# A change to a kernel

A Trainium2 kernel in raw Bass. Each change is traced through the code before it is run; then its result is given, and at the end why.

## The inputs

From the reference program:

~~~python
kernel_name = 'mk_adj_resnorm_d4_adj_r2_b1f5b5'
~~~

The reference program's inputs, by name, type and shape:

~~~text
x: float32 [128, 128, 128]
adj: float32 [128, 128, 128]
nodemask: float32 [128, 128]
L0_gnn_W: float32 [128, 128]
L0_gnn_bias: float32 [128]
L0_gnn_prelu_a: float32 []
L1_gnn_weight: float32 [128, 128]
L1_gnn_bias: float32 [128]
L2_gnn_weight: float32 [5, 128, 128]
L2_gnn_w_ih: float32 [384, 128]
L2_gnn_w_hh: float32 [384, 128]
L2_gnn_b_ih: float32 [384]
L2_gnn_b_hh: float32 [384]
L3_gnn_W1: float32 [5, 128, 256]
L3_gnn_b1: float32 [5, 256]
L3_gnn_W2: float32 [5, 256, 128]
L3_gnn_b2: float32 [5, 128]
L3_gnn_fusion_w: float32 [5]
~~~

## The kernel

This version passes the check below. Parts that the changes do not touch are left out, as marked.

~~~python
from contextlib import ExitStack
import concourse.bass as bass
from concourse import mybir
ALU = mybir.AluOpType
ACT = mybir.ActivationFunctionType
F32 = mybir.dt.float32
BF16 = mybir.dt.bfloat16
F16 = mybir.dt.float16
AX_X = mybir.AxisListType.X
P = 128
EPS = 1e-5
RUNS = [[(0, 25)], [(0, 9)], [(0, 1), (9, 6)], [(6, 3), (12, 3)], [(3, 3), (9, 3)]]
SIZES = [sum(n for _, n in runs) for runs in RUNS]
OFFS = [sum(SIZES[:g]) for g in range(len(SIZES))]
SLOTS = sum(SIZES)
NODES = SIZES[0]
NG = len(RUNS)
SQ = [n * n for n in SIZES]
SQ_OFFS = [sum(SQ[:g]) for g in range(NG)]
def graph_stack_kernel(nc, x, adj, nodemask, w0, bias0, prelu_a, w1, bias1, gw, w_ih, w_hh,
                       b_ih, b_hh, l3_w1, l3_b1, l3_w2, l3_b2, fusion_w, out):
    B, N, D = x.shape
    L = gw.shape[0]
    G4 = 4
    STEPS_A = B // G4
    STREAMS = 4
    ROUNDS = B // (STREAMS * G4)
    GROUPS = B // G4
    ITEMS = GROUPS * L
    TURN = STREAMS * L
    EARLY, LAST_LAG = 13, 22
    ALONE, PIECES = 8, 5
    SLOTS_A = PIECES * (STEPS_A + 4 - ALONE)
    assert SLOTS_A == (ROUNDS - 1) * TURN
    REST = 6
    GC = 16
    STEPS_C = B // GC
    PAIRS = GC // 2
    QUADS = GC // G4
    QN = G4 * NODES
    ROWS_LO = 32
    ADDED = SLOTS - NODES
    GATE = 3 * D
    HC = l3_w1.shape[2] // P
    CS = GC * SLOTS
    SMALL = 6 + NG + NG * HC
    assert N == P and D == P
    an_dram = nc.dram_tensor("an_dram", (B, sum(SQ)), F32, kind="Internal").ap()
# ... lines 49 to 52 left out
    with ctx:
        def sem(name):
            return ctx.enter_context(nc.semaphore(name))
        def sb(name, shape, dt=F32, scope=ctx):
            return scope.enter_context(nc.sbuf_tensor(name, shape, dt))
# ... lines 58 to 72 left out
        eps = sb("eps", [P, GC])
        minus = sb("minus", [P, GC])
        twice_s = sb("twice_s", [P, 1])
        twice_b = sb("twice_b", [P, 1])
# ... lines 77 to 83 left out
        psum = ctx.enter_context(nc.psum_tensor("psum", [P, 8 * 512], F32))
# ... lines 85 to 87 left out
        ADJR = [sb(f"adjr{p}", [P, G4 * N]) for p in range(2)]
        shared = sb("shared", [P, SHARED])
        used = [0]
        def part(shape, dt=F32):
            w = shape[1] * (2 if dt == F16 else 4) // 4
            used[0] += w
            assert used[0] <= SHARED
            return shared[0:shape[0], used[0] - w:used[0]].bitcast(dt)
        HXP = [part([P, 2 * G4 * D], F16) for p in range(2)]
        HTP = [part([P, 2 * G4 * N], F16) for p in range(2)]
        A16 = [part([P, G4 * N], F16) for s in range(STREAMS)]
        HT = [part([P, G4 * N]) for s in range(STREAMS)]
        PT_HI = [part([P, G4 * N], F16) for p in range(2)]
        PT_LO = [part([P, G4 * N], F16) for p in range(2)]
        RT_AT = used[0]
        RT = [part([P, G4 * N]) for p in range(2)]
        ZW = [part([P, G4 * N]) for p in range(2)]
        ZH = [part([P, G4 * N]) for p in range(2)]
        HNP = [part([P, 2 * G4 * D], F16) for p in range(2)]
        HT_HI, HT_LO = [t[:, 0:G4 * N] for t in HTP], [t[:, G4 * N:2 * G4 * N] for t in HTP]
        FTP = [part([P, 2 * G4 * N], F16) for p in range(2)]
        FNP = [part([P, 2 * G4 * D], F16) for p in range(2)] + HXP
        X_OF = [HXP[0], HXP[1], HNP[0], HNP[1]]
        prep0 = RT_AT
        used[0] = 0
        XQ = [part([P, QUADS * D]) for i in range(2)]
        SP_T = part([P, CS])
        STQ = part([P, QUADS * 6])
        MVQ = part([P, QUADS * 2])
        VEQ = part([P, QUADS])
        RSQ = part([P, QUADS])
        OT = part([P, GC * NODES])
        OA = part([P, GC * ADDED])
        HID = [part([P, CS]) for c in range(HC)]
        TT = part([P, CS])
        TN = part([P, PAIRS * P])
# ... lines 124 to 127 left out
        def pieces(t, at=0):
            at = [at]
            def piece(width, rows=P):
                at[0] += width
                return t[0:rows, at[0] - width:at[0]]
            return piece
# ... lines 134 to 142 left out
        w_max, w_min, w_abs = prep(2 * 3 + L), prep(2 * 3 + L), prep(2 * 3 + L)
        w_top, top_all, top_bc = prep(1), prep(1, rows=1), prep(1)
        bound, scale_x, scale_h = prep(3), prep(3), prep(3)
        fw, fmx, fsum = prep(NG), prep(1), prep(1)
        rest = prep(1)
        prep = pieces(v1)
        adj25 = prep(NODES * NODES)
        deg, deg0, dinv = prep(SLOTS), prep(SLOTS), prep(SLOTS)
        cmp_a = v2[:, 0:sum(SQ)]
        tile = pieces(m2)
        ADJ = [tile(G4 * N) for i in range(4)]
        X0 = [tile(G4 * D) for i in range(4)]
        YT0 = tile(G4 * N)
        WS0 = [tile(G4 * D) for i in range(2)]
        tile = pieces(n2)
        ADJT = [tile(G4 * N) for i in range(4)]
        X1 = [tile(G4 * D) for i in range(4)]
        YT1 = tile(G4 * N)
        WS1 = [tile(G4 * D) for i in range(2)]
        bias_kn = [tile(G4 * D // 2).bitcast(BF16)[0:BIAS_K, :] for i in range(2)]
        ones_k = tile(P // 2).bitcast(BF16)[0:BIAS_K, :]
        tile = pieces(X3[1])
        ST0, ST1 = tile(G4 * 6), tile(G4 * 6)
        MV0, MV1 = [tile(G4 * 2) for i in range(2)], [tile(G4 * 2) for i in range(2)]
        NM1 = [tile(G4) for i in range(2)]
        VE0, VE1 = tile(G4), tile(G4)
        RS0, RS1 = [tile(G4) for i in range(2)], [tile(G4) for i in range(2)]
        assert QUADS * D == G4 * D and N == D
        YB = [sb(f"yb{s}", [P, G4 * D]) for s in range(STREAMS)]
        STB = [sb(f"stb{s}", [P, G4 * 6]) for s in range(STREAMS)]
        MVB = [sb(f"mvb{s}", [P, G4 * 2]) for s in range(STREAMS)]
        VEB = [sb(f"veb{s}", [P, G4]) for s in range(STREAMS)]
        RSB = [sb(f"rsb{s}", [P, G4]) for s in range(STREAMS)]
        NMB = [sb(f"nmb{s}", [P, G4]) for s in range(STREAMS)]
        w_ld_tr = sem("w_ld_tr")
        w_ld_raw = sem("w_ld_raw")
        w_ld_a25 = sem("w_ld_a25")
        w_ld_fw = sem("w_ld_fw")
        w_ld_w0, w_ld_w1 = sem("w_ld_w0"), sem("w_ld_w1")
        w_ld_bias = sem("w_ld_bias")
        w_ld_v = sem("w_ld_v")
        w_bias_hi = sem("w_bias_hi")
        w_bias = sem("w_bias")
        w_ident = sem("w_ident")
        w_consts = sem("w_consts")
        w_twice = sem("w_twice")
        w_tr = sem("w_tr")
        w_sc, w_topp = sem("w_sc"), sem("w_topp")
        w_ev = sem("w_ev")
        w_prod = sem("w_prod")
        w_hi = sem("w_hi")
        w_lo = sem("w_lo")
        w_v = sem("w_v")
        w_exp = sem("w_exp")
        l3_v = sem("l3_v")
        l3_pow = sem("l3_pow")
        an_st = sem("an_st")
        m2_zero = sem("m2_zero")
        n2_zero = sem("n2_zero")
        l3_ld = sem("l3_ld")
        a_ld = [sem(f"a_ld{i}") for i in range(4)]
        a_tadj = sem("a_tadj")
        a_adjT = sem("a_adjT")
        a_y0, a_yT0, a_z0 = sem("a_y0"), sem("a_yT0"), sem("a_z0")
        a_y1, a_yT1, a_z1 = sem("a_y1"), sem("a_yT1"), sem("a_z1")
        a_up, a_xu, a_w0 = sem("a_up"), sem("a_xu"), sem("a_w0")
        a_w1 = sem("a_w1")
        a_bs0, a_mv0, a_ve0, a_rs0 = sem("a_bs0"), sem("a_mv0"), sem("a_ve0"), sem("a_rs0")
        a_bs1, a_mv1, a_ve1, a_rs1 = sem("a_bs1"), sem("a_mv1"), sem("a_ve1"), sem("a_rs1")
        a_nmn, a_nm1 = sem("a_nmn"), sem("a_nm1")
        a_x1, a_x2 = sem("a_x1"), sem("a_x2")
        b_lda = [sem(f"b_lda{p}") for p in range(2)]
        b_tr = [sem(f"b_tr{p}") for p in range(2)]
        b_a16, b_sxh, b_sxl, b_h0 = sem("b_a16"), sem("b_sxh"), sem("b_sxl"), sem("b_h0")
        b_hth, b_htl = sem("b_hth"), sem("b_htl")
        b_at, b_ph, b_pl = sem("b_at"), sem("b_ph"), sem("b_pl")
        b_R, b_hn, b_I, b_Z = sem("b_R"), sem("b_hn"), sem("b_I"), sem("b_Z")
        b_r, b_z, b_t1, b_t2, b_n = sem("b_r"), sem("b_z"), sem("b_t1"), sem("b_t2"), sem("b_n")
        b_zh, b_q, b_h = sem("b_zh"), sem("b_q"), sem("b_h")
        b_fh, b_fl, b_ye, b_ym, b_y = sem("b_fh"), sem("b_fl"), sem("b_ye"), sem("b_ym"), sem("b_y")
        b_tf = [sem(f"b_tf{p}") for p in range(2)]
        b_bs, b_mv, b_ve, b_rs, b_nm = sem("b_bs"), sem("b_mv"), sem("b_ve"), sem("b_rs"), sem("b_nm")
        b_nmn, b_x3, b_x3h = sem("b_nmn"), sem("b_x3"), sem("b_x3h")
        c_ldx = [sem(f"c_ldx{i}") for i in range(4)]
        c_s, c_st = sem("c_s"), sem("c_st")
        c_h = [sem(f"c_h{c}") for c in range(HC)]
        c_rh = [sem(f"c_rh{c}") for c in range(HC)]
        c_t, c_tt, c_tts, c_n, c_tn = sem("c_t"), sem("c_tt"), sem("c_tts"), sem("c_n"), sem("c_tn")
        c_o, c_ro, c_add, c_f = sem("c_o"), sem("c_ro"), sem("c_add"), sem("c_f")
        c_xq, c_bsq, c_mvq, c_veq, c_rsq, c_yq = (sem("c_xq"), sem("c_bsq"), sem("c_mvq"), sem("c_veq"),
                                                  sem("c_rsq"), sem("c_yq"))
        b_out = sem("b_out")
        c_outq = [sem(f"c_outq{i}") for i in range(2)]
        block = ctx.enter_context(nc.Block())
        def run_a(eng, role, after):
            for k in range(ALONE):
                role(k, k % 4, lambda lag: 0 <= k - lag < STEPS_A)
                after(k)
        def piece_of(t):
            if not 0 <= t < SLOTS_A:
                return None
            k = ALONE + t // PIECES
            return t % PIECES, k, k % 4, lambda lag: 0 <= k - lag < STEPS_A
        def item(j, it):
            at = it + j // TURN
            if isinstance(at, int) and not 0 <= at < ROUNDS:
                return None
            return j % TURN // STREAMS, j % STREAMS, at
        def run_b(slot):
            def body(it, slots):
                for j in slots:
                    slot(lambda lag: item(j - lag, it), it * TURN + j)
            body(0, range(-EARLY, TURN))
            for it in range(1, ROUNDS - 1):
                body(it, range(TURN))
            body(ROUNDS - 1, range(TURN + 4))
        def nth(x):
            l, s, it = x
            return it * TURN + (l * STREAMS + s + 1)
        def gth(x):
            l, s, it = x
            return it * STREAMS + (s + 1)
        def late(x):
            l, s, it = x
            return it * (TURN - STREAMS) + ((l - 1) * STREAMS + s + 1)
        def turned(x):
            l, s, it = x
            return it * (16 * TURN // 2) + 16 * (l * STREAMS // 2 + s // 2 + 1)
        def turned_last(x):
            l, s, it = x
            return it * (16 * STREAMS // 2) + 16 * (s // 2 + 1)
        def reach(eng, signal, value):
            if not (isinstance(value, int) and value <= 0):
                eng.wait_ge(signal, value)
        def halves(t):
            w = G4 * D
            return t[:, 0:w], t[:, w:2 * w]
        def of_group(t, x):
            l, s, it = x
            return t[:, bass.ds(it * (STREAMS * G4 * D) + s * G4 * D, G4 * D)]
        def a_bank(part, k):
            return bank[5] if part == 1 else bank[7] if part == 0 and k == ALONE else bank[4]
        N_B, I_B, P_B, R_B, Z_B, C_B = bank[0], bank[1], bank[2], bank[3], bank[6], bank[7]
        def run_c(step, slot=None):
            def rest(k):
                first = TURN + 4 + k * REST
                for j in range(first, min(first + REST, TURN + LAST_LAG)):
                    slot(lambda lag: item(j - lag, ROUNDS - 1), (ROUNDS - 1) * TURN + j)
            for k in range(STEPS_C + 2):
                has = lambda lag: 0 <= k - lag < STEPS_C
                if slot is None:
                    step(k, has)
                else:
                    step(k, has, rest)
        def wait_apart(eng, signal, value):
            eng.wait_ge(w_ident, 2)
            eng.wait_ge(signal, value)
        def slots(t, g):
            return t.rearrange("p (s c) -> p s c", c=SLOTS)[:, :, OFFS[g]:OFFS[g] + SIZES[g]]
        def slots2(lo, g):
            two = psum[:, lo * 512:(lo + 2) * 512].rearrange("p (b x) -> p b x", b=2)[:, :, 0:GC // 2 * SLOTS]
            return two.rearrange("p b (s c) -> p b s c", c=SLOTS)[:, :, :, OFFS[g]:OFFS[g] + SIZES[g]]
        def by_group(lo, g):
            second = 0 < g < NG - 1
            c = GC * (OFFS[g] - NODES) if second else GC * NODES if g else 0
            return bank[lo + second][:, c:c + GC * SIZES[g]]
        def grp(t, g):
            return t[:, GC * OFFS[g]:GC * (OFFS[g] + SIZES[g])]
        def per_graph(ap, g):
            return ap.rearrange("p (s n) -> p s n", n=SIZES[g])
        def cols(t, i):
            return t[:, i * P:(i + 1) * P]
        def v4(t):
            return t.rearrange("p (s d) -> p s d", s=G4)
        @block.sync
        def _(sp):
            def load_a(k):
                if k >= 4:
                    sp.wait_ge(a_xu, k - 3)
                m = k % 4
                sp.dma_start(v4(ADJ[m][:, :]), adj_nm[:, k * G4:(k + 1) * G4, :]).then_inc(a_ld[m], 16)
                sp.dma_start(v4(X0[m][:, :]), x_nm[:, k * G4:(k + 1) * G4, :]).then_inc(a_ld[m], 16)
# ... lines 325 to 345 left out
            def load_b(s, it):
                q = it * STREAMS + s
                sp.dma_start(v4(ADJR[s % 2][:, :]), adj_nm[:, bass.ds(q * G4, G4), :]).then_inc(b_lda[s % 2], 16)
            for k in range(4, ALONE - 2):
                load_a(k)
            for s in range(2):
                load_b(s, 0)
            for k in range(ALONE - 2, ALONE):
                load_a(k)
            sp.dma_start(adj25[:, :].rearrange("s (i j) -> s i j", i=NODES),
                         adj[:, 0:NODES, 0:NODES]).then_inc(w_ld_a25, 16)
            for k in range(ALONE, ALONE + 2):
                load_a(k)
            n2v = n2[:, :].rearrange("p (q c) -> p q c", c=2 * SLOTS)
# ... lines 360 to 374 left out
            def load_blocks(t):
                if t == AN_AT:
                    sp.wait_ge(l3_v, L3_AN)
                    sp.dma_start(an_dram, anT[:, :]).then_inc(an_st, 16)
                if t == M2_LOAD:
                    sp.wait_ge(an_st, 16)
                    sp.wait_ge(m2_zero, ZERO_PARTS)
                if t == N2_LOAD:
                    sp.wait_ge(n2_zero, ZERO_PARTS)
                if M2_LOAD <= t:
                    for dst, src in in_m2[(t - M2_LOAD) * M2_PER:(t - M2_LOAD + 1) * M2_PER]:
                        sp.dma_start(dst, src).then_inc(l3_ld, 16)
                if N2_LOAD <= t:
                    for dst, src in in_n2[(t - N2_LOAD) * N2_PER:(t - N2_LOAD + 1) * N2_PER]:
                        sp.dma_start(dst, src).then_inc(l3_ld, 16)
            def blocks(t):
                return t[:, :].rearrange("p (g c) -> p g c", c=P)
# ... lines 392 to 394 left out
            def load_v(i):
                g = i // 2
                if i == 0:
                    sp.wait_ge(l3_v, L3_AN)
                if i % 2 == 0:
                    sp.dma_start(v1[:, g * HC * P:(g + 1) * HC * P], l3_w1[g]).then_inc(w_ld_v, 16)
                else:
                    sp.dma_start(v2[:, g * HC * P:(g + 1) * HC * P].rearrange("p (c d) -> p c d", c=HC),
                                 l3_w2[g].rearrange("(c p) d -> p c d", p=P)).then_inc(w_ld_v, 16)
            def load_c(k, some=range(G4)):
                sp.wait_ge(b_x3, (k + 1) * GC // G4)
                sp.wait_ge(b_x3h, (k + 1) * GC // G4)
                xv = x2[0:NODES, k * GC * D:(k + 1) * GC * D].rearrange("p (q t d) -> p q t d", t=G4, d=D)
                for t in some:
                    sp.dma_start(X3Q[k % 4][t * NODES:(t + 1) * NODES, :].rearrange("p (q d) -> p q d", d=D),
                                 xv[:, :, t, :]).then_inc(c_ldx[k % 4], 16)
            def store_rest(it):
                x = (L - 1, STREAMS - 1, it)
                sp.wait_ge(b_x3, gth(x))
                sp.wait_ge(b_x3h, gth(x))
                g0, g1 = it * STREAMS * G4, (it + 1) * STREAMS * G4
                for lo, hi in ((ROWS_LO, N), (NODES, ROWS_LO)):
                    sp.dma_start(out_nm[lo:hi, g0:g1, :],
                                 x2[lo:hi, g0 * D:g1 * D].rearrange("p (g d) -> p g d", d=D)).then_inc(b_out, 16)
# ... lines 419 to 462 left out
            def store_q(k):
                sp.wait_ge(c_yq, k + 1)
                for t in range(G4):
                    sp.dma_start(out_nm[0:NODES, k * GC + t:(k + 1) * GC:G4, :],
                                 XQ[k % 2][t * NODES:(t + 1) * NODES, :].rearrange("p (q d) -> p q d", d=D))\
                      .then_inc(c_outq[k % 2], 16)
# ... lines 469 to 481 left out
        def _(pool):
# ... lines 483 to 487 left out
            nc.gpsimd.memset(eps[:, :], EPS).then_inc(w_consts, 1)
            nc.gpsimd.memset(minus[:, :], -1.0).then_inc(w_consts, 1)
            nc.gpsimd.memset(ones_row[:, :], 1.0).then_inc(w_consts, 1)
            nc.gpsimd.memset(ones_k, 1.0 / BIAS_ROWS).then_inc(w_consts, 1)
            nc.gpsimd.memset(twice_s[:, :], 1.0 + EPS).then_inc(w_twice, 1)
            nc.gpsimd.memset(twice_b[:, :], EPS * EPS).then_inc(w_twice, 1)
            pool.wait_ge(w_twice, 2)
            nc.gpsimd.memset(twice_s[0:NODES, :], 1.0).then_inc(w_twice, 1)
            nc.gpsimd.memset(twice_b[0:NODES, :], EPS).then_inc(w_twice, 1)
            def rstd(mv, ve, rs, n, s_mv, at, s_ve, s_rs):
                pool.wait_ge(s_mv, at)
                nc.gpsimd.tensor_tensor(ve[:, :], mv.rearrange("p (s t) -> p s t", t=2)[:, :, 1],
                                        eps[:, 0:n], ALU.add).then_inc(s_ve, 1)
                pool.wait_ge(s_ve, at)
                nc.gpsimd.tensor_tensor(rs, ve[:, :], half[:, 0:n], ALU.pow).then_inc(s_rs, 1)
            def second_scale(k, p):
                rstd(MV1[p][:, :], VE1, RS1[p][:, :], G4, a_mv1, k - 3, a_ve1, a_rs1)
                nc.gpsimd.tensor_tensor(NM1[p][:, :], MV1[p][:, 0:2 * G4:2], minus[:, 0:G4], ALU.mult)\
                  .then_inc(a_nmn, 1)
                pool.wait_ge(a_rs1, k - 3)
                pool.wait_ge(a_nmn, k - 3)
                nc.gpsimd.tensor_tensor(NM1[p][:, :], NM1[p][:, :], RS1[p][:, :], ALU.mult)\
                  .then_inc(a_nm1, 1)
            def first_scale(k, p):
                rstd(MV0[p][:, :], VE0, RS0[p][:, :], G4, a_mv0, k - 1, a_ve0, a_rs0)
            def apply_x1(k, m, p):
                pool.wait_ge(a_rs0, k - 1)
                for i in range(G4):
                    last = nc.gpsimd.tensor_scalar(cols(X1[(m - 2) % 4], i), cols(WS0[p], i),
                                                   MV0[p][:, 2 * i:2 * i + 1], RS0[p][:, i:i + 1],
                                                   ALU.subtract, ALU.mult)
                last.then_inc(a_x1, 1)
            def step_a(k, m, has):
                p = m % 2
                if has(2):
                    first_scale(k, p)
                    apply_x1(k, m, p)
                if has(4):
                    second_scale(k, p)
            run_a(pool, step_a, lambda k: None)
            def piece_a(part, k, m, has):
                p = m % 2
                if part == 0 and has(4):
                    second_scale(k, p)
                if part == 1 and has(2):
                    first_scale(k, p)
                if part == 2 and has(2):
                    apply_x1(k, m, p)
            def degrees(t):
                i = t // PIECES * 2 + t % PIECES - 3 - 2 * POW_AT
                if t % PIECES >= 3 and 0 <= i < L3_POWS:
                    if i == 0:
                        pool.wait_ge(l3_v, L3_DEG)
                    c0, c1 = i * 4, min(i * 4 + 4, SLOTS)
                    nc.gpsimd.tensor_tensor(dinv[:, c0:c1], deg[:, c0:c1], half[:, 0:c1 - c0], ALU.pow)\
                      .then_inc(l3_pow, 1)
            def zeros(t):
                w = B * SLOTS // ZERO_PARTS
                if 0 <= t - ZERO_M2 < ZERO_POOL:
                    part = t - ZERO_M2
                    if part == 0:
                        pool.wait_ge(a_x1, STEPS_A)
                    nc.gpsimd.memset(m2[:, part * w:(part + 1) * w], 0.0).then_inc(m2_zero, 1)
                if 0 <= t - ZERO_N2 < ZERO_POOL:
                    part = t - ZERO_N2
                    if part == 0:
                        pool.wait_ge(a_x2, STEPS_A)
                    nc.gpsimd.memset(n2[:, part * w:(part + 1) * w], 0.0).then_inc(n2_zero, 1)
            def slot_b(at, t):
                x = at(0)
                if x and x[0] > 0:
                    l, s, it = x
# ... lines 560 to 608 left out
                if x and x[0] == L - 1:
# ... lines 610 to 619 left out
                    pool.wait_ge(b_nmn, gth(x))
                    nc.gpsimd.tensor_tensor(NMB[s][:, :], NMB[s][:, :], minus[:, 0:G4], ALU.mult).then_inc(b_nm, 1)
            run_b(slot_b)
            def step_c(k, has, rest):
                if has(2):
                    pool.wait_ge(c_mvq, k - 1)
                    nc.gpsimd.tensor_tensor(VEQ[0:QN, :], MVQ[0:QN, 1:2 * QUADS:2], eps[0:QN, 0:QUADS], ALU.add)\
                      .then_inc(c_veq, 1)
                    pool.wait_ge(c_veq, k - 1)
                    nc.gpsimd.tensor_tensor(RSQ[0:QN, :], VEQ[0:QN, :], half[0:QN, 0:QUADS], ALU.pow)\
                      .then_inc(c_rsq, 1)
                rest(k)
            run_c(step_c, slot_b)
        @block.scalar
        def _(act):
            def step_a(k, m, has):
# ... lines 636 to 649 left out
                if has(5):
                    wait_apart(act, a_nm1, k - 4)
                    p = (m - 5) % 2
                    for i in range(G4):
                        last = nc.scalar.activation(x2[:, bass.ds(((k - 5) * G4 + i) * D, D)],
                                                    cols(WS1[p], i), ACT.Identity,
                                                    bias=NM1[p][:, i:i + 1], scale=RS1[p][:, i:i + 1])
                    last.then_inc(a_x2, 1)
            def first_x():
                act.wait_ge(a_x2, 2)
                for s in range(2):
                    nc.scalar.activation(halves(X_OF[s])[0], of_group(x2, (0, s, 0)), ACT.Copy, scale=UP_H)\
                      .then_inc(b_sxh, 1)
            def message_weights(some):
                for l in some:
                    act.wait_ge(w_prod, l + 1)
                    nc.scalar.activation(wx_hi[:, l * GATE:(l + 1) * GATE], bank[5 + l % 3][:, 0:GATE], ACT.Copy)\
                      .then_inc(w_hi, 1)
            def weights(k):
                if k == 1:
                    act.wait_ge(w_tr, 1)
                    nc.scalar.activation(maskT[:, :], bank[5][:, 0:P], ACT.Copy, scale=1.0 / UP_H).then_inc(w_ev, 1)
                    nc.scalar.activation(smallT[:, :], bank[5][:, 2 * P:2 * P + SMALL], ACT.Copy).then_inc(w_ev, 1)
                    act.wait_ge(w_v, W_FMX)
                    nc.scalar.activation(fw[:, :], fw[:, :], ACT.Exp, bias=fmx[:, 0:1], accum_out=fsum[:, 0:1])\
                      .then_inc(w_exp, 1)
                if k == 3:
                    act.wait_ge(w_tr, 2)
                    nc.scalar.activation(wT[:, 0:3 * P], bank[6][:, 0:3 * P], ACT.Copy).then_inc(w_ev, 1)
                    nc.scalar.activation(wT[:, 7 * P:8 * P], bank[6][:, 3 * P:4 * P], ACT.Copy).then_inc(w_ev, 1)
                    nc.scalar.activation(wT[:, 3 * P:7 * P], bank[5][:, :], ACT.Copy).then_inc(w_ev, 1)
                    nc.scalar.activation(wh_hi[:, :], bank[7][:, 0:3 * P], ACT.Copy).then_inc(w_hi, 1)
                if k == 4:
                    message_weights((0, 1))
                if k == 5:
                    message_weights((2, 3))
                if k == 6:
                    message_weights((4,))
                    first_x()
            run_a(act, step_a, weights)
            def apply_x2(g, some):
                p = g % 2
                wait_apart(act, a_nm1, g + 1)
                for i in some:
                    last = nc.scalar.activation(x2[:, (g * G4 + i) * D:(g * G4 + i + 1) * D], cols(WS1[p], i),
                                                ACT.Identity, bias=NM1[p][:, i:i + 1], scale=RS1[p][:, i:i + 1])
                if G4 - 1 in some:
                    last.then_inc(a_x2, 1)
            apply_x2(ALONE - 5, range(G4))
            def piece_a(part, k, m, has):
                if part == 0 and has(3):
                    act.wait_ge(a_y1, k - 2)
                    nc.scalar.activation(YT1[:, :], a_bank(0, k)[:, :], ACT.Copy).then_inc(a_yT1, 1)
                if part == 2 and has(1):
                    act.wait_ge(a_xu, k)
                    nc.scalar.activation(a_bank(1, k)[:, :], a_bank(1, k)[:, :], ACT.Relu).then_inc(a_up, 1)
                if part == 3 and has(0):
                    act.wait_ge(a_tadj, k + 1)
                    act.wait_ge(a_y1, k - 3)
                    nc.scalar.activation(ADJT[m][:, :], a_bank(3, k)[:, :], ACT.Copy).then_inc(a_adjT, 1)
                if part == 4 and has(0):
                    act.wait_ge(a_y0, k + 1)
                    nc.scalar.activation(YT0[:, :], a_bank(4, k)[:, :], ACT.Copy).then_inc(a_yT0, 1)
            def zeros(t):
                w = B * SLOTS // ZERO_PARTS
                if 1 <= t - ZERO_M2 <= ZERO_PARTS - ZERO_POOL:
                    part = ZERO_POOL + t - ZERO_M2 - 1
                    act.wait_ge(m2_zero, 1)
                    nc.scalar.activation(m2[:, part * w:(part + 1) * w], m2[:, 0:w], ACT.Copy).then_inc(m2_zero, 1)
                if 1 <= t - ZERO_N2 <= ZERO_PARTS - ZERO_POOL:
                    part = ZERO_POOL + t - ZERO_N2 - 1
                    act.wait_ge(n2_zero, 1)
                    nc.scalar.activation(n2[:, part * w:(part + 1) * w], n2[:, 0:w], ACT.Copy).then_inc(n2_zero, 1)
            def support_out(k):
                act.wait_ge(c_s, k + 1)
                nc.scalar.activation(SP_T[:, :].rearrange("p (b x) -> p b x", b=2),
                                     psum[:, 2 * 512:4 * 512].rearrange("p (b x) -> p b x", b=2)[:, :, 0:CS // 2],
                                     ACT.Copy).then_inc(c_st, 1)
            def slot_b(at, t):
                x = at(2)
                if x:
# ... lines 731 to 733 left out
                    reach(act, b_Z, n - 2)
                    nc.scalar.activation(PT_HI[s % 2][:, :], P_B, ACT.Copy, scale=UP_P / UP_H).then_inc(b_ph, 1)
                x = at(3)
                if x:
# ... lines 738 to 740 left out
                    reach(act, b_h, n - 1)
                    nc.scalar.activation(C_B, RT[s % 2][:, :], ACT.Tanh, bias=nbn[:, 0:1], scale=nunscale[:, 0:1])\
                      .then_inc(b_n, 1)
                x = at(0)
# ... lines 745 to 748 left out
                    act.wait_ge(b_hn, n - 2)
                    act.wait_ge(b_tr[s % 2], turned(x) - 16)
                    if l == 1 and s < 2:
                        act.wait_ge(b_h0, gth(x) + 2)
                    nc.scalar.activation(HT_HI[s % 2], HT[s][:, :], ACT.Copy).then_inc(b_hth, 1)
                x = at(4)
                if x and x[0] == L - 1:
                    l, s, it = x
                    if gth(x) == GROUPS - 1:
                        support_out(0)
                    act.wait_ge(b_h, nth(x))
                    reach(act, b_tf[s % 2], turned_last(x) - 16)
                    nc.scalar.activation(halves(FTP[s % 2])[0], HT[s][:, :], ACT.Copy).then_inc(b_fh, 1)
                a = piece_of(t)
                if a:
                    piece_a(*a)
                zeros(t)
                x = at(2)
                if x:
                    l, s, it = x
                    n = nth(x)
                    act.wait_ge(b_R, n)
                    nc.scalar.activation(RT[s % 2][:, :], R_B, ACT.Sigmoid,
                                         bias=brz[:, 0:1], scale=unscale[:, 0:1]).then_inc(b_r, 1)
                if a and a[0] in (2, 3) and a[3](4):
                    apply_x2(a[1] - 4, (0, 1) if a[0] == 2 else (2, 3))
                x = at(-12)
                if x and x[0] == 0 and x[1] < 2 and x[2] > 0:
                    l, s, it = x
                    act.wait_ge(a_x2, gth(x))
                    reach(act, b_at, nth(x) - TURN)
                    reach(act, b_ye, gth(x) - 6)
                    nc.scalar.activation(halves(X_OF[s])[0], of_group(x2, x), ACT.Copy, scale=UP_H).then_inc(b_sxh, 1)
                x = at(-1)
                if x and x[0] == 0 and x[1] >= 2:
                    l, s, it = x
                    act.wait_ge(a_x2, gth(x))
                    reach(act, b_at, nth(x) - STREAMS)
                    nc.scalar.activation(halves(X_OF[s])[0], of_group(x2, x), ACT.Copy, scale=UP_H).then_inc(b_sxh, 1)
                x = at(21)
                if x and x[0] == L - 1:
                    l, s, it = x
                    wait_apart(act, b_nm, gth(x))
                    for i in range(G4 // 2):
                        last = nc.scalar.activation(
                            x2[:, bass.ds(it * (STREAMS * G4 * D) + (s * G4 + i) * D, D)], cols(YB[s], i),
                            ACT.Identity, bias=NMB[s][:, i:i + 1], scale=RSB[s][:, i:i + 1])
                    last.then_inc(b_x3h, 1)
                x = at(2)
                if x:
# ... lines 799 to 801 left out
                    nc.scalar.activation(ZW[s % 2][:, :], Z_B, ACT.Sigmoid,
                                         bias=brz[:, 1:2], scale=unscale[:, 1:2]).then_inc(b_z, 1)
            act.wait_ge(w_v, W_ALL)
            act.wait_ge(w_sc, W_SCALED + 2)
            run_b(slot_b)
            def step_c(k, has, rest):
# ... lines 808 to 816 left out
                if has(0):
# ... lines 818 to 820 left out
                    for g in range(NG):
                        last = nc.scalar.activation(grp(HID[0], g), by_group(0, g), ACT.Relu,
                                                    bias=b1T[:, g * HC:g * HC + 1])
                    last.then_inc(c_rh[0], 1)
                if has(1):
# ... lines 826 to 828 left out
                    for g in range(NG):
                        c = OFFS[g] - NODES
                        nc.scalar.activation(oa[:, :, :, c:c + SIZES[g]] if g else ov, slots2(2, g), ACT.Relu,
                                             bias=nwb2[:, g:g + 1], scale=nw[:, g:g + 1]).then_inc(c_ro, 1)
                if has(0):
                    act.wait_ge(c_t, k + 1)
# ... lines 835 to 839 left out
        def _(dve):
            def norm(tile, st, mv, n, s_in, at, s_bs, s_mv):
                wait_apart(dve, s_in, at)
                for i in range(n):
                    last = nc.vector.bn_stats(st[:, 6 * i:6 * i + 6], tile[:, i * D:(i + 1) * D])
                last.then_inc(s_bs, 1)
                wait_apart(dve, s_bs, at)
                for i in range(n):
                    last = nc.vector.bn_aggr(mv[:, 2 * i:2 * i + 2], st[:, 6 * i:6 * i + 6])
                last.then_inc(s_mv, 1)
            def apply(dst, tile, mv, rs, n, s_rs, at, s_out):
                dve.wait_ge(s_rs, at)
                for i in range(n):
                    last = nc.vector.tensor_scalar(dst(i), tile[:, i * D:(i + 1) * D], mv[:, 2 * i:2 * i + 1],
                                                   rs[:, i:i + 1], ALU.subtract, ALU.mult)
                last.then_inc(s_out, 1)
            scaled = [0]
            def chain(ins):
                scaled[0] += 1
                ins.then_inc(w_sc, 1)
                dve.wait_ge(w_sc, scaled[0])
            def blocks(lo, n):
                return sc_raw[:, lo * P:(lo + n) * P].rearrange("p (g d) -> p g d", g=n)
            def weights_top():
                dve.wait_ge(w_ld_raw, 16 * 3)
                chain(nc.vector.tensor_reduce(w_max[:, :], blocks(0, 2 * 3 + L), AX_X, ALU.max))
                chain(nc.vector.tensor_reduce(w_min[:, :], blocks(0, 2 * 3 + L), AX_X, ALU.min))
                chain(nc.vector.scalar_tensor_tensor(w_abs[:, :], w_min[:, :], -1.0, w_max[:, :], ALU.mult, ALU.max))
                chain(nc.vector.tensor_reduce(w_top[:, :], w_abs[:, 6:6 + L], AX_X, ALU.max))
                assert scaled[0] == W_TOP
            def weights_all():
                dve.wait_ge(w_topp, 1)
                chain(nc.vector.tensor_reduce(top_all[:, :], bank[6][0:1, 0:P], AX_X, ALU.max))
                chain(nc.vector.tensor_scalar(w_abs[:, 3:6], w_abs[:, 3:6], UP_P / UP_H, None, ALU.mult))
# ... lines 874 to 894 left out
                def four(t, lo, hi):
                    return t[lo:hi, 0:D].unsqueeze(1).to_broadcast([hi - lo, G4, D])
# ... lines 897 to 911 left out
            def link(ins):
                count[0] += 1
                ins.then_inc(w_v, 1)
                dve.wait_ge(w_v, count[0])
            def fusion_top():
                dve.wait_ge(w_ld_fw, 16)
                link(nc.vector.tensor_reduce(fmx[:, :], fw[:, :], AX_X, ALU.max))
                link(nc.vector.tensor_scalar(fmx[:, :], fmx[:, :], -1.0, None, ALU.mult))
                assert count[0] == W_FMX
            def gate_biases():
                dve.wait_ge(w_ev, 2)
                link(nc.vector.tensor_tensor(brz[:, :], bih[:, 0:2], bhh[:, 0:2], ALU.add))
                link(nc.vector.tensor_scalar(nbn[:, :], bih[:, 2:3], -1.0, None, ALU.mult))
                link(nc.vector.tensor_scalar(bhn[:, :], bhh[:, 2:3], scale_x[:, 2:3], UP_P, ALU.mult, ALU.mult))
                dve.wait_ge(w_exp, 1)
                link(nc.vector.reciprocal(fsum[:, :], fsum[:, :]))
                link(nc.vector.tensor_scalar(nw[:, :], fw[:, :], fsum[:, 0:1], None, ALU.mult))
                link(nc.vector.tensor_tensor(nwb2[:, :], nw[:, :], b2T[:, :], ALU.mult))
                assert count[0] == W_ALL
            def message_weights(some):
                for l in some:
                    dve.wait_ge(w_hi, l + 2)
                    sl = slice(l * GATE, (l + 1) * GATE)
                    nc.vector.tensor_tensor(wx_lo[:, sl], bank[5 + l % 3][:, 0:GATE], wx_hi[:, sl],
                                            ALU.subtract).then_inc(w_lo, 1)
# ... lines 937 to 941 left out
            def scaled_in(g, lo, hi):
                d = dinv[:, OFFS[g]:OFFS[g] + SIZES[g]]
                return nc.vector.tensor_tensor(an[g][:, lo:hi, :], ca[g].rearrange("s i j -> s j i")[:, lo:hi, :],
                                               d.unsqueeze(1).to_broadcast([P, hi - lo, SIZES[g]]), ALU.mult)
# ... lines 946 to 996 left out
            def sloped(k, m, z):
                dve.wait_ge(a_z0, k)
                if k >= 3:
                    dve.wait_ge(a_x1, k - 2)
                nc.vector.scalar_tensor_tensor(WS0[(m - 1) % 2][:, :], z[:, :], alpha[:, 0:1],
                                               X0[(m - 1) % 4][:, :], ALU.mult, ALU.add).then_inc(a_xu, 1)
            def bent(k, m, u):
                dve.wait_ge(a_up, k)
                dve.wait_ge(w_bias, 7)
                nc.vector.scalar_tensor_tensor(WS0[(m - 1) % 2][:, :], u[:, :], rest[:, 0:1],
                                               WS0[(m - 1) % 2][:, :], ALU.mult, ALU.add).then_inc(a_w0, 1)
            def second_sum(k, m, z):
                p = (m - 3) % 2
                dve.wait_ge(a_z1, k - 2)
                if k >= 5:
                    dve.wait_ge(a_x2, k - 4)
                nc.vector.tensor_tensor(WS1[p][:, :], z[:, :], X1[(m - 3) % 4][:, :], ALU.add).then_inc(a_w1, 1)
            def step_a(k, m, has):
                if has(1):
                    sloped(k, m, bank[2])
                if has(3):
                    second_sum(k, m, bank[4])
                if has(1):
                    bent(k, m, bank[2])
                    p = (m - 1) % 2
                    norm(WS0[p], ST0, MV0[p], G4, a_w0, k, a_bs0, a_mv0)
                if has(3):
                    p = (m - 3) % 2
                    norm(WS1[p], ST1, MV1[p], G4, a_w1, k - 2, a_bs1, a_mv1)
            def first_x():
                for s in range(2):
                    hi, lo = halves(X_OF[s])
                    dve.wait_ge(b_sxh, s + 1)
                    nc.vector.scalar_tensor_tensor(lo, of_group(x2, (0, s, 0)), UP_H, hi, ALU.mult, ALU.subtract)\
                      .then_inc(b_sxl, 1)
            def first_adjacency():
                for s in range(2):
                    dve.wait_ge(b_lda[s], 16)
                    nc.vector.tensor_scalar(A16[s][:, :], ADJR[s][:, :], 0.0, None, ALU.not_equal).then_inc(b_a16, 1)
# ... lines 1036 to 1057 left out
            def piece_a(part, k, m, has):
                if part == 0 and has(4) and k > ALONE:
                    p = m % 2
                    norm(WS1[p], ST1, MV1[p], G4, a_w1, k - 3, a_bs1, a_mv1)
                if part == 1 and has(2) and k > ALONE:
                    p = m % 2
                    norm(WS0[p], ST0, MV0[p], G4, a_w0, k - 1, a_bs0, a_mv0)
                if part == 2 and has(1):
                    sloped(k, m, a_bank(1, k))
                if part == 3 and has(3):
                    second_sum(k, m, a_bank(2, k))
                if part == 4 and has(1):
                    bent(k, m, a_bank(1, k))
            def slot_b(at, t):
                x = at(18)
                if x and x[0] == L - 1:
                    l, s, it = x
                    wait_apart(dve, b_y, gth(x))
                    for i in range(G4):
                        last = nc.vector.bn_stats(STB[s][:, 6 * i:6 * i + 6], cols(YB[s], i))
                    last.then_inc(b_bs, 1)
                x = at(22)
                if x and x[0] == L - 1:
                    l, s, it = x
                    wait_apart(dve, b_rs, gth(x))
                    for i in range(G4 // 2, G4):
                        last = nc.vector.tensor_scalar(
                            x2[:, bass.ds(it * (STREAMS * G4 * D) + (s * G4 + i) * D, D)], cols(YB[s], i),
                            MVB[s][:, 2 * i:2 * i + 1], RSB[s][:, i:i + 1], ALU.subtract, ALU.mult)
                    last.then_inc(b_x3, 1)
# ... lines 1088 to 1134 left out
                if x:
                    l, s, it = x
                    dve.wait_ge(b_ph, nth(x))
                    nc.vector.scalar_tensor_tensor(PT_LO[s % 2][:, :], P_B, UP_P / UP_H, PT_HI[s % 2][:, :],
                                                   ALU.mult, ALU.subtract).then_inc(b_pl, 1)
                for lag, some in ((-10, (0, 1)), (0, (2, 3))):
                    x = at(lag)
                    if x and x[0] == 0 and x[1] in some and (x[1] >= 2 or x[2] > 0):
                        l, s, it = x
                        hi, lo = halves(X_OF[s])
# ... lines 1145 to 1148 left out
            def apply_q(k):
                xq = XQ[k % 2]
                wait_apart(dve, c_rsq, k + 1)
                for i in range(QUADS):
                    last = nc.vector.tensor_scalar(xq[0:QN, i * D:(i + 1) * D], xq[0:QN, i * D:(i + 1) * D],
                                                   MVQ[0:QN, 2 * i:2 * i + 1], RSQ[0:QN, i:i + 1],
                                                   ALU.subtract, ALU.mult)
                last.then_inc(c_yq, 1)
# ... lines 1157 to 1204 left out
        def _(pe):
            mm = nc.tensor.matmul
            def products(some):
                for l in some:
                    if l == 2:
                        pe.wait_ge(w_lo, 1)
                    elif l > 2:
                        pe.wait_ge(w_lo, l - 1)
                    mm(bank[5 + l % 3][:, 0:GATE], cols(wT, 3 + l), wT[:, 0:GATE], start=True, stop=True)\
                        .then_inc(w_prod, 1)
            def weights(k):
# ... lines 1216 to 1230 left out
                if k == 3:
                    pe.wait_ge(w_sc, W_SCALED)
                    pe.wait_ge(w_ev, 2)
                    for g in range(3):
                        nc.tensor.transpose(bank[6][:, g * P:(g + 1) * P], cols(sc_raw, g), ident[:, :])
                        nc.tensor.transpose(bank[7][:, g * P:(g + 1) * P], cols(sc_raw, 3 + g), ident[:, :])
                    for l in range(L):
                        dst = bank[5][:, l * P:(l + 1) * P] if l < 4 else bank[6][:, 3 * P:4 * P]
                        last = nc.tensor.transpose(dst, cols(sc_raw, 6 + l), ident[:, :])
                    last.then_inc(w_tr, 1)
                if k == 4:
# ... lines 1242 to 1245 left out
                if k == 6:
                    products((4,))
            def four(dst, lhs, rhs, signal, bias=None):
                if bias is not None:
                    mm(dst[:, :], ones_k, bias, start=True, stop=False)
                for i in range(G4):
                    last = mm(cols(dst, i), lhs(i), rhs(i), start=bias is None, stop=bias is None or i == G4 - 1)
                last.then_inc(signal, 1)
            def step_a(k, m, has):
                if has(1):
                    pe.wait_ge(a_yT0, k)
                    if has(2):
                        pe.wait_ge(a_w0, k - 1)
                    four(bank[2], lambda i: cols(YT0, i), lambda i: w0_sb[:, :], a_z0, bias_kn[0])
                if has(0):
                    pe.wait_ge(a_ld[m], (k - m) * 8 + 32)
                    if has(1):
                        pe.wait_ge(a_adjT, k)
                    for i in range(G4):
                        last = nc.tensor.transpose(cols(bank[0], i), cols(ADJ[m], i), ident[:, :])
                    last.then_inc(a_tadj, 1)
                if has(3):
                    mp = (m - 3) % 4
                    pe.wait_ge(a_x1, k - 2)
                    four(bank[3], lambda i: cols(X1[mp], i), lambda i: cols(ADJT[mp], i), a_y1)
                if has(0):
                    pe.wait_ge(a_adjT, k + 1)
                    four(bank[1], lambda i: cols(X0[m], i), lambda i: cols(ADJT[m], i), a_y0)
                if has(3):
                    pe.wait_ge(a_yT1, k - 2)
                    if has(4):
                        pe.wait_ge(a_w1, k - 3)
                    four(bank[4], lambda i: cols(YT1, i), lambda i: w1_sb[:, :], a_z1, bias_kn[1])
            pe.wait_ge(w_ident, 2)
            pe.wait_ge(w_consts, 5)
            run_a(pe, step_a, weights)
            def piece_a(part, k, m, has):
                dst = a_bank(part, k)
                if part == 0 and has(3):
                    mp = (m - 3) % 4
                    pe.wait_ge(a_x1, k - 2)
                    if has(1):
                        pe.wait_ge(a_yT0, k)
                    else:
                        pe.wait_ge(a_w1, k - 3)
                    four(dst, lambda i: cols(X1[mp], i), lambda i: cols(ADJT[mp], i), a_y1)
                if part == 1 and has(1):
                    pe.wait_ge(a_yT0, k)
                    pe.wait_ge(a_w0, k - 1)
                    if k == ALONE:
                        pe.wait_ge(w_lo, L)
                    four(dst, lambda i: cols(YT0, i), lambda i: w0_sb[:, :], a_z0, bias_kn[0])
                if part == 2 and has(3):
                    pe.wait_ge(a_yT1, k - 2)
                    if k == ALONE:
                        pe.wait_ge(a_w1, k - 3)
                    four(dst, lambda i: cols(YT1, i), lambda i: w1_sb[:, :], a_z1, bias_kn[1])
                if part == 3 and has(0):
                    pe.wait_ge(a_ld[m], k // 4 * 32 + 32)
                    pe.wait_ge(a_w1, k - 2)
                    for i in range(G4):
                        last = nc.tensor.transpose(cols(dst, i), cols(ADJ[m], i), ident[:, :])
                    last.then_inc(a_tadj, 1)
                if part == 4 and has(0):
                    pe.wait_ge(a_adjT, k + 1)
                    four(dst, lambda i: cols(X0[m], i), lambda i: cols(ADJT[m], i), a_y0)
            W2 = 2 * SLOTS
            def support(k):
                pe.wait_ge(c_ldx[k % 4], 16 * G4 * (k // 4 + 1))
                w4 = G4 * SLOTS
                for q in range(QUADS):
                    c = q % 2 * w4
                    last = mm(bank[2 + q // 2][:, c:c + w4], X3Q[k % 4][0:QN, q * D:(q + 1) * D],
                              m2[0:QN, (k * QUADS + q) * w4:(k * QUADS + q + 1) * w4], start=True, stop=True)
                last.then_inc(c_s, 1)
            def hi_passes(dst, w_h, w_l, col, h, start):
                mm(dst, w_h[:, col:col + P], h[:, :], start=start, stop=False)
                mm(dst, w_l[:, col:col + P], h[:, :], start=False, stop=False)
            def lo_pass(dst, w_h, col, lo, stop):
                return mm(dst, w_h[:, col:col + P], lo[:, :], start=False, stop=stop)
            def slot_b(at, t):
                x = at(2)
                if x:
                    l, s, it = x
                    p, n = s % 2, nth(x)
                    if n == 1:
                        pe.wait_ge(w_lo, L + 1)
                        pe.wait_ge(a_w0, ALONE - 1)
                    if l == 0:
                        pe.wait_ge(b_tr[p], turned(x))
                    else:
                        pe.wait_ge(b_hth, late(x))
                    reach(pe, b_r, n - 1)
# ... lines 1339 to 1342 left out
                    if l == 0:
                        pe.wait_ge(b_a16, gth(x))
                        pe.wait_ge(b_sxl, gth(x))
                    else:
                        pe.wait_ge(b_tr[p], turned(x))
                    reach(pe, b_pl, n - 1)
                    for h, half in enumerate(halves(X_OF[s] if l == 0 else HNP[p])):
                        for i in range(G4):
                            last = mm(cols(P_B, i), cols(half, i), cols(A16[s], i), start=h == 0 and i == 0,
                                      stop=h == 1 and i == G4 - 1, skip_group_check=True)
                    last.then_inc(b_at, 1)
# ... lines 1354 to 1393 left out
                def hid(c, lo):
                    for g in range(NG):
                        last = mm(by_group(lo, g), v1[:, (g * HC + c) * P:(g * HC + c + 1) * P],
                                  slots(SP_T[:, :], g), start=True, stop=True)
                    last.then_inc(c_h[c], 1)
# ... lines 1399 to 1422 left out
                    hid(1, 6)
                    if has(2):
                        pe.wait_ge(c_xq, k - 1)
                    for c in range(HC):
                        pe.wait_ge(c_rh[c], k + 1)
                        for g in range(NG):
                            last = mm(by_group(4, g), v2[:, (g * HC + c) * P:(g * HC + c + 1) * P],
                                      grp(HID[c], g), start=c == 0 and g < 2, stop=c == HC - 1 and g >= NG - 2,
                                      skip_group_check=True)
                    last.then_inc(c_t, 1)
            run_c(step_c)
W_FMX, W_ALL = 2, 8
W_TOP, W_SCALED = 4, 14
UP_H, UP_P, W_LIMIT = 64.0, 16.0, 16384.0
ADDS = [(0, 9, 0), (9, 6, 10), (0, 1, 9), (6, 3, 16), (12, 3, 19), (3, 3, 22), (9, 3, 25)]
ADDS_FREE = 2
TT_ON_ACT, TT_ON_DVE = (0, 4), (1, 2, 3)
SHARED = 12288
BIAS_ROWS, BIAS_K = 32, 96
L3_FROM, L3_DEG, L3_AN, L3_POWS = 23, 6, 12, 14
POW_AT = 8
L3_AGAIN = 12
AN_AT = 106
ZERO_PARTS, ZERO_POOL = 8, 4
ZERO_M2, ZERO_N2 = 128, 140
M2_LOAD, M2_PER = 134, 2
N2_LOAD, N2_PER = 146, 1
V_LOAD = 112
L3_LOADS = 4 * sum(len(r) for r in RUNS) + 2 * NG
_INS = ['x', 'adj', 'nodemask', 'L0_gnn_W', 'L0_gnn_bias', 'L0_gnn_prelu_a', 'L1_gnn_weight', 'L1_gnn_bias',
        'L2_gnn_weight', 'L2_gnn_w_ih', 'L2_gnn_w_hh', 'L2_gnn_b_ih', 'L2_gnn_b_hh', 'L3_gnn_W1', 'L3_gnn_b1',
        'L3_gnn_W2', 'L3_gnn_b2', 'L3_gnn_fusion_w']
def kernel(**inputs):
    import numpy as _np
    import concourse.bacc as _bacc
    from concourse import mybir as _mybir
    from concourse.bass_utils import run_bass_kernel_spmd as _run
    nc = _bacc.Bacc("TRN2", target_bir_lowering=False, num_devices=1)
    arrays, args = {}, []
    for name in _INS:
        a = _np.ascontiguousarray(inputs[name])
        if a.ndim == 0:
            a = a.reshape(1)
        arrays[f"in_{name}_dram"] = a
        args.append(nc.dram_tensor(f"in_{name}_dram", a.shape, _mybir.dt.from_np(a.dtype), kind="ExternalInput").ap())
    shape = tuple(inputs['x'].shape)
    args.append(nc.dram_tensor("out_0_dram", shape, _mybir.dt.float32, kind="ExternalOutput").ap())
    graph_stack_kernel(nc, *args)
    r = _run(nc, [arrays], core_ids=[0])
    return r.results[0]["out_0_dram"]
~~~

## The check

Each version is built for the chip and then run in the instruction-level simulator with its race detector on. The run must end, and the outputs must be finite and agree with the reference within bounds. A version can fail by a data race, a semaphore race, a deadlock, NaN or inf, wrong values, a read of memory that it has not written, or a refusal by the build. The simulator fills memory that was never written with NaN and refuses most reads of bytes that still belong to an earlier tile. The race detector takes semaphore waits and drains, with what follows from them, as order. Queue order serves between TensorE's matmuls and transposes, except in the row-tile case below; on another engine it does not order a compute instruction's write after an earlier compute instruction's read, whatever the distance. It also counts as data races, when nothing orders them, two engines on one PSUM bank and 32-partition quadrant, reads included; two matmuls from different row tiles of one tiling mode into one bank and quadrant; and two Pool instructions in which different Q7 cores both read or both write the same 16 partitions, the cores being counted from each operand's start partition. A wait on an engine's compute instruction covers its earlier compute instructions. Most reads of SBUF or PSUM bytes last written under another tensor's name are refused, padding included.

## Change 1, to the kernel above

~~~diff
--- before.py
+++ after.py
@@ -164,7 +164,7 @@
         tile = pieces(X3[1])
         ST0, ST1 = tile(G4 * 6), tile(G4 * 6)
         MV0, MV1 = [tile(G4 * 2) for i in range(2)], [tile(G4 * 2) for i in range(2)]
-        NM1 = [tile(G4) for i in range(2)]
+        NM0, NM1 = [tile(G4) for i in range(2)], [tile(G4) for i in range(2)]
         VE0, VE1 = tile(G4), tile(G4)
         RS0, RS1 = [tile(G4) for i in range(2)], [tile(G4) for i in range(2)]
         assert QUADS * D == G4 * D and N == D
@@ -210,6 +210,7 @@
         a_bs0, a_mv0, a_ve0, a_rs0 = sem("a_bs0"), sem("a_mv0"), sem("a_ve0"), sem("a_rs0")
         a_bs1, a_mv1, a_ve1, a_rs1 = sem("a_bs1"), sem("a_mv1"), sem("a_ve1"), sem("a_rs1")
         a_nmn, a_nm1 = sem("a_nmn"), sem("a_nm1")
+        a_nmn0, a_nm0 = sem("a_nmn0"), sem("a_nm0")
         a_x1, a_x2 = sem("a_x1"), sem("a_x2")
         b_lda = [sem(f"b_lda{p}") for p in range(2)]
         b_tr = [sem(f"b_tr{p}") for p in range(2)]
@@ -510,6 +511,13 @@
                   .then_inc(a_nm1, 1)
             def first_scale(k, p):
                 rstd(MV0[p][:, :], VE0, RS0[p][:, :], G4, a_mv0, k - 1, a_ve0, a_rs0)
+                if k >= ALONE:
+                    nc.gpsimd.tensor_tensor(NM0[p][:, :], MV0[p][:, 0:2 * G4:2], minus[:, 0:G4], ALU.mult)\
+                      .then_inc(a_nmn0, 1)
+                    pool.wait_ge(a_rs0, k - 1)
+                    pool.wait_ge(a_nmn0, k - ALONE + 1)
+                    nc.gpsimd.tensor_tensor(NM0[p][:, :], NM0[p][:, :], RS0[p][:, :], ALU.mult)\
+                      .then_inc(a_nm0, 1)
             def apply_x1(k, m, p):
                 pool.wait_ge(a_rs0, k - 1)
                 for i in range(G4):
@@ -531,8 +539,6 @@
                     second_scale(k, p)
                 if part == 1 and has(2):
                     first_scale(k, p)
-                if part == 2 and has(2):
-                    apply_x1(k, m, p)
             def degrees(t):
                 i = t // PIECES * 2 + t % PIECES - 3 - 2 * POW_AT
                 if t % PIECES >= 3 and 0 <= i < L3_POWS:
@@ -696,6 +702,14 @@
                 if G4 - 1 in some:
                     last.then_inc(a_x2, 1)
             apply_x2(ALONE - 5, range(G4))
+            def apply_x1(k, some):
+                p = k % 2
+                wait_apart(act, a_nm0, k - ALONE + 1)
+                for i in some:
+                    last = nc.scalar.activation(cols(X1[(k - 2) % 4], i), cols(WS0[p], i), ACT.Identity,
+                                                bias=NM0[p][:, i:i + 1], scale=RS0[p][:, i:i + 1])
+                if G4 - 1 in some:
+                    last.then_inc(a_x1, 1)
             def piece_a(part, k, m, has):
                 if part == 0 and has(3):
                     act.wait_ge(a_y1, k - 2)
@@ -770,8 +784,10 @@
                     act.wait_ge(b_R, n)
                     nc.scalar.activation(RT[s % 2][:, :], R_B, ACT.Sigmoid,
                                          bias=brz[:, 0:1], scale=unscale[:, 0:1]).then_inc(b_r, 1)
-                if a and a[0] in (2, 3) and a[3](4):
-                    apply_x2(a[1] - 4, (0, 1) if a[0] == 2 else (2, 3))
+                if a and a[0] in (1, 2) and a[3](4):
+                    apply_x2(a[1] - 4, (0, 1) if a[0] == 1 else (2, 3))
+                if a and a[0] in (3, 4) and a[3](2):
+                    apply_x1(a[1], (0, 1) if a[0] == 3 else (2, 3))
                 x = at(-12)
                 if x and x[0] == 0 and x[1] < 2 and x[2] > 0:
                     l, s, it = x
~~~

### Trace

1. The diff, in order:
- `NM0` is cut from `X3[1]` beside `NM1`: two tiles of 4 words.
- Semaphores `a_nmn0` and `a_nm0` are added.
- Pool `first_scale` gains, for `k >= ALONE`, two `tensor_tensor` ops that make `NM0[p]` = -mean * rstd, incrementing `a_nmn0` then `a_nm0`.
- Pool `piece_a` loses its part 2, which was `apply_x1` with the `a_x1` increment.
- Scalar gains `apply_x1(k, some)`, writing `X1[(k - 2) % 4]` from `WS0[p]`, `NM0[p]`, `RS0[p]`, and incrementing `a_x1`.
- In scalar `slot_b`, `apply_x2` moves from parts 2 and 3 to parts 1 and 2, and `apply_x1` is placed in parts 3 and 4, after `zeros(t)`.

2. Sizes. `adj25` has P rows and is loaded from `adj[:, 0:NODES, 0:NODES]`, so B = 128. Then STEPS_A = 32, ROUNDS = 8, TURN = 20, and SLOTS_A = 5 * 28 = 140, which agrees with 7 * 20. Pieces run k = 8..35, with t = (k - 8) * 5 + part. For has(2), k ends at 33.

3. Is the `X3[1]` carving still in bounds? The old sum is 48 + 32 + 8 + 8 + 16 = 112 words and the new one is 120. The width of `X3[1]` is not printed, but the growth is 32 bytes per partition and the buffer is a staging tile. Nothing printed suggests an overrun.

4. Are the new operands legal and written first? The Pool ops read `MV0[p][:, 0:8:2]`, 4 elements, and `minus[:, 0:4]`, all in SBUF. The page on ScalarE gives func(scale * in + bias) with [128,1] operands, so x * rs + (-mean * rs) equals (x - mean) * rs. For k = 8, `a_nmn0` must reach 8 - 8 + 1 = 1, which is the first increment. `a_nm0` >= 1 likewise. For k = 9 both are 2, and for k = 33 both are 26. Counts agree.

5. Do the two new Pool ops have their read-after-write waits? The second reads `NM0` and `RS0`. It stands behind `pool.wait_ge(a_rs0, k - 1)` and `pool.wait_ge(a_nmn0, k - ALONE + 1)`. Both producers are covered. Removing Pool's part 2 also removes its `a_rs0` wait, but the new wait in `first_scale` carries the same value, and scalar reaches `RS0` through `a_nm0`.

6. Can `WS0[p]` be overwritten under scalar's read? `sloped(k)` writes `WS0[(k - 1) % 2]` after `dve.wait_ge(a_x1, k - 2)`. The reader of that buffer is `apply_x1` of step k - 1, whose increment gives exactly k - 2. The increment is on the last of four activations, and a wait covers the earlier ones. That closes it.

7. Can `X1[(k - 2) % 4]` be overwritten while tile k - 6 is still read? DVE's `second_sum` of step k - 3 reads it, after `a_z1` from PE, which follows PE's `a_y1` reads. DVE's norm at step k part 1 comes later, feeds `a_mv0`, then Pool, then `a_nm0`, then scalar. Ordered for k = 9 on; the k = 8 norm is in the solitary steps, whose printed `step_a` has `second_sum` before it.

8. `RS0[p]`, `NM0[p]` and `MV0[p]` are rewritten two steps on. DVE's norm at k follows `sloped(k - 1)`, which waits `a_x1` >= k - 3, the value set by scalar's step k - 2. Pool waits for that norm through `a_mv0`. No race here.

9. Middle trip, k = 20. Scalar part 1 (t = 61) waits `a_nm1` >= 17, from Pool's part 0, fed by DVE's norm in part 0. Scalar part 3 (t = 63) waits `a_nm0` >= 13, from Pool part 1. The increment `a_x1` = 19 arrives in t = 64. PE's part 0 of k = 21 waits `a_x1` >= 19 in t = 65, and DVE `sloped(21)` in t = 67. No cycle in the steady state among the printed lines.

10. Who else waits on `a_x1`? Pool `zeros`: at t - ZERO_M2 = 0, so t = 128, it does `pool.wait_ge(a_x1, STEPS_A)`, that is 32, before the first memset of `m2`. Solitary steps k = 2..7 give 6 increments; pieces k = 8..33 give 26, total 32. Before the change the 32nd came from Pool's own part 2 of k = 33, t = 127, just ahead. Now it comes from scalar's part 4 of k = 33, t = 25 * 5 + 4 = 129.

11. What does scalar meet before that? Its `slot_b` order is `piece_a(*a)`, `zeros(t)`, then the sigmoid, then `apply_x2` / `apply_x1`. At t = 129, `1 <= t - ZERO_M2 <= 4` holds with 1, so scalar first executes `act.wait_ge(m2_zero, 1)`. The increment of `a_x1` to 32 stands later in the same slot.

12. Could another instruction raise `m2_zero` first? Pool's four memsets and scalar's four copies make ZERO_PARTS = 8, the amount sync waits for. Pool's first memset is behind `a_x1` >= 32; scalar's first copy is behind `m2_zero` >= 1. The line that calls Pool's `zeros` is left out, but its placement cannot matter: that memset needs the 32nd increment wherever it stands. So scalar waits for `m2_zero`, Pool waits for `a_x1`, and the producer of `a_x1` = 32 is behind scalar's wait. The cycle is closed on every schedule, as ScalarE's queue is strict FIFO.

13. The `n2` side for comparison: Pool waits `a_x2` >= 32 at t = 140; the last `apply_x2` is k = 35 part 2, t = 137. That one is fine, but is never reached.

14. Weighing. The rewritten data path appears ordered in SBUF, with matching counts and correct arithmetic. The certain fault is the wait cycle at slots 128 and 129 between Pool's `m2` zeroing and scalar's copies. No earlier race was found in the printed lines. The forecast is a deadlock.

Verdict before the run: it deadlocks (chance of passing: 3 in 100).

### Result

The version deadlocked.

~~~text
DeadlockException: Deadlock detected!
simulate(): machine quiescent with 14 timeline(s) still parked — deadlock:
  Core 0: PL waits for ACT, ACT waits for PL.
  Core 0: PL is stuck at I-2560 (Memset, kernel.py:556): a_x1 (Sem156) is 31 and must be >= 32. ACT I-5701 (Activation, kernel.py:709) would add 1, but comes 4 instructions after I-5695, where ACT is stuck.
  Core 0: ACT is stuck at I-5695 (Activation, kernel.py:732): m2_zero (Sem125) is 0 and must be >= 1. PL I-2560 (Memset, kernel.py:556) would add 1, but PL is stuck at it; 7 more instructions would add to it.
  Core 0: SP is stuck at I-631 (DmaTransposeAnt, kernel.py:439): b_htl (Sem167) is 101 and must be >= 102. PL I-2565 (TensorTensor, kernel.py:567) would add 1, but comes 3 instructions after I-2560, where PL is stuck; 26 more instructions would add to it.
  Core 0: PE is stuck at I-16402 (Matmult, kernel.py:1338): b_r
~~~

## Trying a fix

Steps 10 to 12 found this fault. PL at I-2560 is Pool's first `m2` memset, with `a_x1` 31 of 32. ACT at I-5695 is scalar's first `m2` copy, with `m2_zero` 0 of 1. I-5701 is the last `apply_x1` activation. The message is cut at PE's `b_r`.

~~~diff
--- before.py
+++ after.py
@@ -777,5 +777,4 @@
                 if a:
                     piece_a(*a)
-                zeros(t)
                 x = at(2)
                 if x:
@@ -789,4 +788,5 @@
                 if a and a[0] in (3, 4) and a[3](2):
                     apply_x1(a[1], (0, 1) if a[0] == 3 else (2, 3))
+                zeros(t)
                 x = at(-12)
                 if x and x[0] == 0 and x[1] < 2 and x[2] > 0:
~~~

At t = 129 scalar now gives the 32nd `a_x1` before its wait on `m2_zero`, so Pool's memset can start. The new risk is the `b_R` wait before `apply_x1` while Pool is held. PE's stop at `b_r` suggests that this `b_R` has already come. Scalar's copies follow its `WS0` reads through Pool's memset, and all zeroing counts stay. A hidden race after slot 129, or an overrun of `X3[1]`, remains possible; a pass is likely. Chance of passing: 86 in 100.

The patched version passed the check.

The run confirms the reorder for the check; the patched version was not run on a chip. It cures the fault and keeps the whole change. Pool's memset at t = 128 now waits for scalar's slot 129. The call also moves the `n2` copies, outside the cycle and not tested apart. "The new risk is the `b_R` wait" is inexact: that wait already preceded `apply_x1`. Reading `b_R` as already reached rested on left-out lines.

## Why change 1 failed

The rule comes from the code: a wait can pass only if its increment is not queued behind another wait in the same cycle. In the starting kernel Pool itself issued the 32nd `a_x1` increment at t = 127, ahead of its own `m2` memset, so scalar's wait on `m2_zero` depended on nothing that scalar had still to do.

A chip would hang too: the same waits are in the program, and the Trainium skill's TensorE page gives ScalarE a strict FIFO queue.

The trace in hindsight. The forecast was right, and steps 10 to 12 decided it. Step 3 rested on a left-out line: the width of `X3[1]` is not printed, and "a staging tile" does not give it. The patched version keeps the same carving and passed, which settles that doubt for the check.

To carry over. When an increment moves to another engine or to a later place in its queue, list every wait that needs it and check that its producer does not first wait, in its own queue, on something that can come only after one of those waits has passed.
